# Moving the state turn of the late layers from TensorE to DMA transposes, with per-layer lags for the head and rest work

A Trainium2 kernel in raw Bass, reviewed for correctness before it was run.

## The reference

~~~python
import numpy as np
import jax
import jax.numpy as jnp
def _softmax(x, axis=-1):
    return jax.nn.softmax(x, axis=axis)
def _gelu(x):
    return jax.nn.gelu(x, approximate=True)
def _silu(x):
    return jax.nn.silu(x)
def _sigmoid(x):
    return jax.nn.sigmoid(x)
def _layernorm(x, axis=-1, eps=1e-05):
    m = jnp.mean(x, axis=axis, keepdims=True)
    v = jnp.var(x, axis=axis, keepdims=True)
    return (x - m) / jnp.sqrt(v + eps)
def _scatter_add(tgt, idx, src, axis=0):
    return tgt.at[idx].add(src)
def _segment_sum(src, seg, n):
    return jax.ops.segment_sum(src, seg, n)
kernel_name = 'mk_rec_standalone_d1_rec_r8_596371'
def setup_inputs(seed: int=0):
    np.random.seed(seed)
    _w = jnp.asarray
    def _rec_inputs():
        import jax
        import jax.numpy as jnp
        _rk = jax.random.key(seed)
        r_state = -0.000928989 + 1.00043 * jax.random.normal(jax.random.fold_in(_rk, 1), (2048, 256), jnp.float32)
        r_token = jax.random.randint(jax.random.fold_in(_rk, 2), (2048,), 49, 31986, jnp.int32)
        return (r_state, r_token)
    r_state, r_token = _rec_inputs()
    def _L0_rec_setup():
        import jax, jax.numpy as jnp
        import numpy as np
        VOCAB = 4000
        HIDDEN = 256
        NLAYERS = 6
        BATCH = 512
        key = jax.random.key(seed)
        k1, k2, k3, k4 = jax.random.split(key, 4)
        state = jax.random.normal(k1, (BATCH, HIDDEN), dtype=jnp.float32)
        token = jax.random.randint(k2, (BATCH,), 0, VOCAB, dtype=jnp.int32)
        ih = jax.random.normal(k3, (NLAYERS, VOCAB, HIDDEN), dtype=jnp.float32) * 0.02
        hh = jax.random.normal(k4, (NLAYERS, HIDDEN, HIDDEN), dtype=jnp.float32) * 0.02
        return {'state': state, 'token': token, 'ih': ih, 'hh': hh}
    _L0_rec_all = _L0_rec_setup()
    _L0_rec_in = {k: v for k, v in _L0_rec_all.items() if k in ('ih', 'hh')}
    del _L0_rec_all
    return {'r_state': r_state, 'r_token': r_token, 'L0_rec_ih': _L0_rec_in['ih'], 'L0_rec_hh': _L0_rec_in['hh']}
def reference(r_state, r_token, L0_rec_ih, L0_rec_hh):
    import jax
    import jax.numpy as jnp
    def _L0_rec_ref(state, token, ih, hh):
        import jax, jax.numpy as jnp
        import numpy as np
        VOCAB = 4000
        HIDDEN = 256
        NLAYERS = 6
        BATCH = 512
        n_layers = ih.shape[0]
        for i in range(n_layers):
            gate = ih[i][token]
            state = jnp.tanh(state + jnp.matmul(state, hh[i]) * gate)
        return state
    y = _L0_rec_ref(r_state, r_token, L0_rec_ih, L0_rec_hh)
    return y
_drawn_inputs = setup_inputs
def setup_inputs(seed=0):
    import zlib
    import numpy as np
    out = dict(_drawn_inputs(seed))
    spreads = {}
    factors = {'L0_rec_ih': 3.854, 'L0_rec_hh': 3.835}
    for name, (base, spread) in spreads.items():
        noise = np.random.default_rng([zlib.crc32(name.encode()), seed]).standard_normal(out[name].shape)
        drawn = base * np.exp(spread * noise) if base else spread * noise
        out[name] = jnp.asarray(drawn.astype(out[name].dtype))
    for name, factor in factors.items():
        out[name] = (out[name] * factor).astype(out[name].dtype)
    return out
~~~

## The kernel before

This version passed the check below.

~~~python
import concourse.bass as bass
from concourse import mybir
from contextlib import ExitStack
def gated_recurrence(nc, state_cols, token, gates_first, gates_mid, gates_late, weights, out):
    fp32, fp16 = mybir.dt.float32, mybir.dt.float16
    i32, u32 = mybir.dt.int32, mybir.dt.uint32
    ALU = mybir.AluOpType
    ACT = mybir.ActivationFunctionType
    P = 128
    HID, ROWS = state_cols.shape
    LAYERS = weights.shape[0]
    VOCAB = gates_mid.shape[0]
    TILES = ROWS // P
    PAIR = 2
    PAIRS = TILES // PAIR
    KC = HID // P
    WIDE = PAIR * HID
    CHUNKS = [(0, 1), (1, 3), (3, LAYERS)]
    TABLES = [gates_first, gates_mid, gates_late]
    LAST = LAYERS - 1
    LOOPS = [(1, 3), (3, LAST)]
    LAG = 4
    NU = 8
    PRODUCT_BANK = [q % 2 for q in range(PAIRS)]
    TURNED_BANK = [q % 4 for q in range(PAIRS)]
    POOL_ADDS = {1: (0,), 3: (1, 3, 5, 7), LAST: (0, 2, 4, 6)}
    GATHERED = {1: 4, 2: 2}
    WARM = 9
    AHEAD = 3
    SUM_AT = {1: 0, 2: 1, 3: 2, 4: 3, 5: 4}
    SCALES_AT = {3: (0, 0, 1), 7: (1, 1, LAYERS - 1)}
    HEAD_AT, REST_AT = 4, 5
    SPLIT = LAYERS - 1
    TOP = 14
    STATE_SCALE = float(2 ** 15)
    MANTISSA, BIAS = 23, 127
    def pool_adds(layer):
        since = [first for first in POOL_ADDS if first <= layer]
        return POOL_ADDS[max(since)] if since else ()
    with ExitStack() as ctx:
        def sb(name, shape, dt):
            return ctx.enter_context(nc.sbuf_tensor(name, shape, dt))
        def sem(name):
            return ctx.enter_context(nc.semaphore(name))
        state = sb("state", [P, TILES, HID], fp32)
        first_cols = sb("first_cols", [P, KC, ROWS], fp32)
        head = sb("head", [P, PAIRS, KC, PAIR * P], fp16)
        rest = sb("rest", [P, PAIRS, KC, PAIR * P], fp16)
        gates = sb("gates", [P, TILES, LAYERS, HID], fp32)
        sums = sb("sums", [P, NU, PAIR, HID], fp32)
        w_full = sb("w_full", [P, LAYERS, KC * HID], fp32)
        w_head = sb("w_head", [P, SPLIT, KC * HID], fp16)
        w_rest = sb("w_rest", [P, SPLIT, KC * HID], fp16)
        w_abs = sb("w_abs", [P, KC * HID], fp32)
        w_sum = sb("w_sum", [P, SPLIT], fp32)
        w_total = sb("w_total", [P, SPLIT], fp32)
        w_expo = sb("w_expo", [P, SPLIT], i32)
        w_up = sb("w_up", [P, SPLIT], i32)
        w_down = sb("w_down", [P, SPLIT], i32)
        ones = sb("ones", [P, P], fp32)
        ident = sb("ident", [P, P], fp32)
        tok = sb("tok", [P, TILES], i32)
        wrap = sb("wrap", [P, TILES], fp32)
        tok_wrapped = sb("tok_wrapped", [P, TILES], fp32)
        index = sb("index", [P, TILES], u32)
        products = [ctx.enter_context(nc.psum_tensor(f"products{i}", [P, PAIR, HID], fp32)) for i in range(max(PRODUCT_BANK) + 1)]
        turned = [ctx.enter_context(nc.psum_tensor(f"turned{i}", [P, KC, PAIR * P], fp32)) for i in range(max(TURNED_BANK) + 1)]
        first_rows = ctx.enter_context(nc.psum_tensor("first_rows", [P, PAIR, HID], fp32))
        totals = ctx.enter_context(nc.psum_tensor("totals", [P, P], fp32))
        tok_in = sem("tok_in")
        w_in = [sem(f"w_in{l}") for l in range(LAYERS)]
        cols_in = [sem(f"cols_in{q}") for q in range(PAIRS)]
        rows_ready = sem("rows_ready")
        gates_in = [[sem(f"gates{c}_in{q}") for q in range(PAIRS)] for c in range(len(CHUNKS))]
        ident_zero = sem("ident_zero")
        ident_ready = sem("ident_ready")
        ones_ready = sem("ones_ready")
        index_steps = sem("index_steps")
        scale_steps = sem("scale_steps")
        w_sum_ready = sem("w_sum_ready")
        total_ready = sem("total_ready")
        w_head_ready = sem("w_head_ready")
        w_rest_ready = sem("w_rest_ready")
        product_ready = sem("product_ready")
        gated_ready = sem("gated_ready")
        vector_added = sem("vector_added")
        pool_added = sem("pool_added")
        state_ready = sem("state_ready")
        turned_ready = sem("turned_ready")
        head_ready = sem("head_ready")
        rest_ready = sem("rest_ready")
        stored = sem("stored")
        INDEX_STEPS = 3
        SCALE_STEPS = 4
        def since_bank(banks, q):
            return next(n for n in range(1, PAIRS + 1) if banks[(q - n) % PAIRS] == banks[q])
        def pair_rows(t, q):
            return t[:, PAIR * q:PAIR * (q + 1), :]
        block = ctx.enter_context(nc.Block())
        def w_parts(l):
            cut = bass.ds(l * (KC * HID), KC * HID)
            whole = w_full[:, 1:, :].rearrange("p l n -> p (l n)")[:, cut]
            return (whole, lambda w: w[:, :, :].rearrange("p l n -> p (l n)")[:, cut],
                    w_up[:, :].bitcast(fp32)[:, bass.ds(l, 1)])
        class Layer:
            def __init__(self, at, low):
                self.at, self.low = at, low
            def count(self, per_layer, before):
                return self.at * per_layer + before
            def adds(self, q, pool):
                def made(l, upto=PAIRS):
                    return sum((p in pool_adds(l)) == pool for p in range(upto))
                base = sum(made(l) for l in range(self.low))
                here = made(self.low, q + 1)
                if isinstance(self.at, int):
                    return base + here
                return self.at * made(self.low) + (base - self.low * made(self.low) + here)
        def layers(eng, step):
            step(Layer(0, 0))
            for lo, hi in LOOPS:
                with eng.Fori(lo, hi) as at:
                    step(Layer(at, lo))
            step(Layer(LAST, LAST))
        @block.sync
        def _(sp):
            sp.dma_start(tok[:, :], token.rearrange("(p t) -> p t", t=TILES)).then_inc(tok_in, 16)
            cols_v = state_cols.rearrange("(c k) r -> k c r", c=KC)
            def load_cols(q):
                cols = slice(q * PAIR * P, (q + 1) * PAIR * P)
                sp.dma_start(first_cols[:, :, cols], cols_v[:, :, cols]).then_inc(cols_in[q], 16)
            def load_weights(l):
                sp.dma_start(w_full[:, l, :].rearrange("p (c n) -> p c n", c=KC),
                             weights[l].rearrange("(c p) n -> p c n", c=KC)).then_inc(w_in[l], 16)
            load_cols(0)
            load_weights(0)
            for q in range(1, AHEAD):
                load_cols(q)
            load_weights(1)
            for q in range(AHEAD, PAIRS):
                sp.wait_ge(product_ready, q - AHEAD + 1)
                load_cols(q)
                if q - AHEAD + 2 < LAYERS:
                    load_weights(q - AHEAD + 2)
            out_v = out.rearrange("(p t) h -> p t h", t=TILES)
            for q in range(PAIRS):
                sp.wait_ge(state_ready, LAST * PAIRS + q + 1)
                sp.dma_start(pair_rows(out_v, q), pair_rows(state, q)).then_inc(stored, 16)
            sp.wait_ge(stored, 16 * PAIRS)
        @block.gpsimd
        def _(pool):
            nc.gpsimd.memset(ident[:, :], 0.0).then_inc(ident_zero, 1)
            pool.wait_ge(ident_zero, 1)
            nc.gpsimd.affine_select(out=ident[:, :], in_=ident[:, :], compare_op=ALU.not_equal, fill=1.0,
                                    base=0, pattern=[[-1, P]], channel_multiplier=1).then_inc(ident_ready, 1)
            pool.wait_ge(index_steps, INDEX_STEPS)
            def gather(c, pairs):
                lo, hi = CHUNKS[c]
                for t in range(PAIR * pairs.start, PAIR * pairs.stop):
                    pool.indirect_dma_start(
                        gates[:, t, lo:hi, :].rearrange("p l h -> p (l h)"), None, TABLES[c],
                        bass.IndirectOffsetOnAxis(ap=index[:, t:t + 1], axis=0),
                    ).then_inc(gates_in[c][t // PAIR], 16)
            def add_states(layer):
                for q in pool_adds(layer.low):
                    pool.wait_ge(gated_ready, layer.count(PAIRS, q + 1))
                    nc.gpsimd.tensor_tensor(sums[:, q % NU], sums[:, q % NU], pair_rows(state, q),
                                            ALU.add).then_inc(pool_added, 1)
            gather(0, range(PAIRS))
            for l, pairs in GATHERED.items():
                gather(l, range(pairs))
                add_states(Layer(l, LOOPS[0][0]))
                gather(l, range(pairs, PAIRS))
            with pool.Fori(*LOOPS[1]) as at:
                add_states(Layer(at, LOOPS[1][0]))
            add_states(Layer(LAST, LAST))
        @block.tensor
        def _(pe):
            def product(layer, q):
                bank = products[PRODUCT_BANK[q]]
                if layer.low == 0:
                    pe.wait_ge(cols_in[q], 16)
                    if q == 0:
                        pe.wait_ge(w_in[0], 16)
                else:
                    pe.wait_ge(rest_ready, layer.count(PAIRS, q + 1 - PAIRS))
                if layer.low > 0 and q == 0:
                    pe.wait_ge(w_rest_ready, layer.count(1, 0))
                last_user = since_bank(PRODUCT_BANK, q)
                if layer.low > 0 or q >= last_user:
                    pe.wait_ge(gated_ready, layer.count(PAIRS, q + 1 - last_user))
                for j in range(PAIR):
                    if layer.low == 0:
                        for k in range(KC):
                            cols = (PAIR * q + j) * P
                            last = nc.tensor.matmul(bank[:, j, :], first_cols[:, k, cols:cols + P],
                                                    w_full[:, 0, k * HID:(k + 1) * HID],
                                                    start=(k == 0), stop=(k == KC - 1))
                        continue
                    terms = [(s, w, k) for k in range(KC) for s, w in ((head, w_head), (head, w_rest), (rest, w_head))]
                    for n, (s, w, k) in enumerate(terms):
                        cut = bass.ds((layer.at - 1) * (KC * HID) + k * HID, HID)
                        last = nc.tensor.matmul(bank[:, j, :], s[:, q, k, j * P:(j + 1) * P],
                                                w[:, :, :].rearrange("p l n -> p (l n)")[:, cut],
                                                start=(n == 0), stop=(n == len(terms) - 1))
                last.then_inc(product_ready, 1)
            def turn(layer, q):
                pe.wait_ge(state_ready, layer.count(PAIRS, q + 1))
                last_user = since_bank(TURNED_BANK, q)
                if layer.low > 0 or q >= last_user:
                    pe.wait_ge(rest_ready, layer.count(PAIRS, q + 1 - last_user))
                for j in range(PAIR):
                    for k in range(KC):
                        last = nc.tensor.transpose(turned[TURNED_BANK[q]][:, k, j * P:(j + 1) * P],
                                                   state[:, PAIR * q + j, k * P:(k + 1) * P], ident[:, :])
                last.then_inc(turned_ready, 1)
            def turn_first(q):
                if q >= 1:
                    pe.wait_ge(vector_added, q)
                for j in range(PAIR):
                    for k in range(KC):
                        cols = (PAIR * q + j) * P
                        last = nc.tensor.transpose(first_rows[:, j, k * P:(k + 1) * P],
                                                   first_cols[:, k, cols:cols + P], ident[:, :])
                last.then_inc(rows_ready, 1)
            pe.wait_ge(ones_ready, 1)
            for _ in range(WARM):
                nc.tensor.matmul(totals[:, :], ones[:, :], ones[:, :], start=True, stop=True)
            pe.wait_ge(ident_ready, 1)
            def step(layer):
                for q in range(PAIRS):
                    product(layer, q)
                    if layer.low == 0:
                        turn_first(q)
                    if q >= LAG and layer.low < LAST:
                        turn(layer, q - LAG)
                    elif q < LAG and layer.low > 0:
                        turn(Layer(layer.at - 1, max(layer.low - 1, 0)), PAIRS + q - LAG)
                    if layer.low == 0 and q in SCALES_AT:
                        _, lo, hi = SCALES_AT[q]
                        pe.wait_ge(w_sum_ready, hi)
                        nc.tensor.matmul(totals[:, lo:hi], ones[:, :], w_sum[:, lo:hi],
                                         start=True, stop=True).then_inc(total_ready, 1)
            layers(pe, step)
        @block.scalar
        def _(act):
            def make_head(layer, q):
                act.wait_ge(turned_ready, layer.count(PAIRS, q + 1))
                nc.scalar.activation(head[:, q], turned[TURNED_BANK[q]][:, :, :], ACT.Copy,
                                     scale=STATE_SCALE).then_inc(head_ready, 1)
            def w_make_head(l):
                full, part, up = w_parts(l)
                nc.scalar.activation(part(w_head), full, ACT.Copy, scale=up).then_inc(w_head_ready, 1)
            def new_state(layer, q):
                if q in pool_adds(layer.low):
                    act.wait_ge(pool_added, layer.adds(q, True))
                else:
                    act.wait_ge(vector_added, layer.adds(q, False))
                nc.scalar.activation(pair_rows(state, q), sums[:, q % NU], ACT.Tanh).then_inc(state_ready, 1)
            def step(layer):
                for q in range(PAIRS):
                    if q >= LAG and layer.low < LAST:
                        make_head(layer, q - LAG)
                    elif q < LAG and layer.low > 0:
                        make_head(Layer(layer.at - 1, max(layer.low - 1, 0)), PAIRS + q - LAG)
                    new_state(layer, q)
                    if layer.low == 0 and q in SUM_AT:
                        l = SUM_AT[q]
                        act.wait_ge(w_in[1 + l], 16)
                        if l >= 1:
                            act.wait_ge(w_sum_ready, l)
                        nc.scalar.activation(w_abs[:, :], w_full[:, 1 + l, :], ACT.Abs,
                                             accum_out=w_sum[:, l:l + 1]).then_inc(w_sum_ready, 1)
                    if layer.low < LAST and q == HEAD_AT:
                        act.wait_ge(scale_steps, (1 if layer.low == 0 else 2) * SCALE_STEPS)
                        w_make_head(layer.at)
            layers(act, step)
        @block.vector
        def _(dve):
            nc.vector.memset(ones[:, :], 1.0).then_inc(ones_ready, 1)
            dve.wait_ge(tok_in, 16)
            nc.vector.tensor_scalar(wrap[:, :], tok[:, :], 0.0, float(VOCAB), ALU.is_lt,
                                    ALU.mult).then_inc(index_steps, 1)
            dve.wait_ge(index_steps, 1)
            nc.vector.tensor_tensor(tok_wrapped[:, :], tok[:, :], wrap[:, :], ALU.add).then_inc(index_steps, 1)
            dve.wait_ge(index_steps, 2)
            nc.vector.tensor_scalar(index[:, :], tok_wrapped[:, :], 0.0, float(VOCAB - 1), ALU.max,
                                    ALU.min).then_inc(index_steps, 1)
            def gated(layer, q):
                dve.wait_ge(product_ready, layer.count(PAIRS, q + 1))
                chunk = [c for c, (lo, hi) in enumerate(CHUNKS) if lo <= layer.low < hi][0]
                dve.wait_ge(gates_in[chunk][q], 16 * PAIR)
                if layer.low > 0 or q >= NU:
                    dve.wait_ge(state_ready, layer.count(PAIRS, q + 1 - NU))
                g = gates[:, PAIR * q:PAIR * (q + 1), layer.at, :] if isinstance(layer.at, int) else \
                    gates[:, PAIR * q:PAIR * (q + 1), :, :].rearrange("p t l h -> p t (l h)")[:, :, bass.ds(layer.at * HID, HID)]
                if layer.low == 0:
                    nc.vector.tensor_tensor(sums[:, q % NU], products[PRODUCT_BANK[q]][:, :, :], g,
                                            ALU.mult).then_inc(gated_ready, 1)
                else:
                    down = w_down[:, :].bitcast(fp32)[:, bass.ds(layer.at - 1, 1)]
                    nc.vector.scalar_tensor_tensor(out=sums[:, q % NU], in0=products[PRODUCT_BANK[q]][:, :, :], scalar=down,
                                                   in1=g, op0=ALU.mult, op1=ALU.mult).then_inc(gated_ready, 1)
            def add_state(layer, q):
                dve.wait_ge(gated_ready, layer.count(PAIRS, q + 1))
                if layer.low == 0:
                    dve.wait_ge(rows_ready, q + 1)
                old = first_rows[:, :, :] if layer.low == 0 else pair_rows(state, q)
                nc.vector.tensor_tensor(sums[:, q % NU], sums[:, q % NU], old, ALU.add).then_inc(vector_added, 1)
            def make_rest(layer, q):
                dve.wait_ge(head_ready, layer.count(PAIRS, q + 1))
                nc.vector.scalar_tensor_tensor(out=rest[:, q], in0=turned[TURNED_BANK[q]][:, :, :], scalar=STATE_SCALE,
                                               in1=head[:, q], op0=ALU.mult,
                                               op1=ALU.subtract).then_inc(rest_ready, 1)
            def w_make_rest(l):
                dve.wait_ge(w_head_ready, l + 1)
                full, part, up = w_parts(l)
                nc.vector.scalar_tensor_tensor(out=part(w_rest), in0=full, scalar=up, in1=part(w_head),
                                               op0=ALU.mult, op1=ALU.subtract).then_inc(w_rest_ready, 1)
            REST_LAG = LAG + 1
            def scales(group, lo, hi):
                done = group * SCALE_STEPS
                dve.wait_ge(total_ready, group + 1)
                nc.vector.tensor_scalar(w_total[:, lo:hi], totals[:, lo:hi], 2.0 ** -90, None,
                                        ALU.max).then_inc(scale_steps, 1)
                dve.wait_ge(scale_steps, done + 1)
                nc.vector.tensor_scalar(w_expo[:, lo:hi], w_total[:, lo:hi].bitcast(i32), 0x7F800000, None,
                                        ALU.bitwise_and).then_inc(scale_steps, 1)
                dve.wait_ge(scale_steps, done + 2)
                nc.vector.tensor_scalar(w_up[:, lo:hi], w_expo[:, lo:hi], -1.0,
                                        float((2 * BIAS + TOP) << MANTISSA),
                                        ALU.mult, ALU.add).then_inc(scale_steps, 1)
                nc.vector.tensor_scalar(w_down[:, lo:hi], w_expo[:, lo:hi], -float((TOP + 15) << MANTISSA), None,
                                        ALU.add).then_inc(scale_steps, 1)
            def step(layer):
                for q in range(PAIRS):
                    gated(layer, q)
                    if q >= REST_LAG and layer.low < LAST:
                        make_rest(layer, q - REST_LAG)
                    elif q < REST_LAG and layer.low > 0:
                        make_rest(Layer(layer.at - 1, max(layer.low - 1, 0)), PAIRS + q - REST_LAG)
                    if q not in pool_adds(layer.low):
                        add_state(layer, q)
                    if layer.low == 0 and q in SCALES_AT:
                        scales(*SCALES_AT[q])
                    if layer.low < LAST and q == REST_AT:
                        w_make_rest(layer.at)
            layers(dve, step)
def kernel(**inputs):
    import numpy as _np
    import concourse.bacc as _bacc
    from concourse import mybir as _mybir
    from concourse.bass_utils import run_bass_kernel_spmd as _run
    state = _np.asarray(inputs["r_state"])
    token = _np.asarray(inputs["r_token"])
    ih = _np.asarray(inputs["L0_rec_ih"])
    hh = _np.asarray(inputs["L0_rec_hh"])
    rows, hid = state.shape
    layers, vocab, _ = ih.shape
    def together(lo, hi):
        return ih[lo:hi].transpose(1, 0, 2).reshape(vocab, (hi - lo) * hid)
    host = {
        "state_cols": state.reshape(128, rows // 128, hid).transpose(2, 1, 0).reshape(hid, rows),
        "token": token,
        "gates_first": together(0, 1),
        "gates_mid": together(1, 3),
        "gates_late": together(3, layers),
        "weights": hh,
    }
    nc = _bacc.Bacc("TRN2", target_bir_lowering=False, num_devices=1)
    arrays, args = {}, []
    for name, a in host.items():
        a = _np.ascontiguousarray(a)
        arrays[f"in_{name}"] = a
        args.append(nc.dram_tensor(f"in_{name}", a.shape, _mybir.dt.from_np(a.dtype), kind="ExternalInput").ap())
    args.append(nc.dram_tensor("out_0", (rows, hid), _mybir.dt.float32, kind="ExternalOutput").ap())
    gated_recurrence(nc, *args)
    r = _run(nc, [arrays], core_ids=[0])
    return r.results[0]["out_0"]
~~~

## The change

The kernel runs a six-layer gated tanh recurrence and splits each new state into an fp16 head and rest for the next layer's matmuls. For layers 3 and 4 the change builds the split in row layout straight from `state` and lets `dma_start_transpose` on the sync queue produce `split_cols`, which frees TensorE from fp32 transposes and the engines from PSUM reads. Layers 0 to 2 keep the TensorE turn. A generator `due` issues each engine's delayed work with a lag chosen by how the layer is turned, so that the DMA layers can start their head and rest sooner, and layers 3 to 5 are unrolled.

~~~diff
--- before.py
+++ after.py
@@ -17,14 +17,17 @@
     WIDE = PAIR * HID
     CHUNKS = [(0, 1), (1, 3), (3, LAYERS)]
     TABLES = [gates_first, gates_mid, gates_late]
     LAST = LAYERS - 1
-    LOOPS = [(1, 3), (3, LAST)]
-    LAG = 4
+    LOOP = (1, 3)
+    DMA_TURNS = 3
+    TURN_LAG = (4, None)
+    HEAD_LAG = (4, 1)
+    REST_LAG = (5, 3)
     NU = 8
     PRODUCT_BANK = [q % 2 for q in range(PAIRS)]
     TURNED_BANK = [q % 4 for q in range(PAIRS)]
-    POOL_ADDS = {1: (0,), 3: (1, 3, 5, 7), LAST: (0, 2, 4, 6)}
+    POOL_ADDS = {1: (0,), 3: (0, 1, 3, 4, 5, 7), LAST: (0, 2, 4, 6)}
     GATHERED = {1: 4, 2: 2}
     WARM = 9
     AHEAD = 3
     SUM_AT = {1: 0, 2: 1, 3: 2, 4: 3, 5: 4}
@@ -43,10 +46,10 @@
         def sem(name):
             return ctx.enter_context(nc.semaphore(name))
         state = sb("state", [P, TILES, HID], fp32)
         first_cols = sb("first_cols", [P, KC, ROWS], fp32)
-        head = sb("head", [P, PAIRS, KC, PAIR * P], fp16)
-        rest = sb("rest", [P, PAIRS, KC, PAIR * P], fp16)
+        split_cols = sb("split_cols", [P, PAIRS, 2, PAIR, KC, P], fp16)
+        split_rows = sb("split_rows", [P, PAIRS, 2, PAIR, HID], fp16)
         gates = sb("gates", [P, TILES, LAYERS, HID], fp32)
         sums = sb("sums", [P, NU, PAIR, HID], fp32)
         w_full = sb("w_full", [P, LAYERS, KC * HID], fp32)
         w_head = sb("w_head", [P, SPLIT, KC * HID], fp16)
@@ -63,9 +66,9 @@
         wrap = sb("wrap", [P, TILES], fp32)
         tok_wrapped = sb("tok_wrapped", [P, TILES], fp32)
         index = sb("index", [P, TILES], u32)
         products = [ctx.enter_context(nc.psum_tensor(f"products{i}", [P, PAIR, HID], fp32)) for i in range(max(PRODUCT_BANK) + 1)]
-        turned = [ctx.enter_context(nc.psum_tensor(f"turned{i}", [P, KC, PAIR * P], fp32)) for i in range(max(TURNED_BANK) + 1)]
+        turned = [ctx.enter_context(nc.psum_tensor(f"turned{i}", [P, PAIR, KC, P], fp32)) for i in range(max(TURNED_BANK) + 1)]
         first_rows = ctx.enter_context(nc.psum_tensor("first_rows", [P, PAIR, HID], fp32))
         totals = ctx.enter_context(nc.psum_tensor("totals", [P, P], fp32))
         tok_in = sem("tok_in")
         w_in = [sem(f"w_in{l}") for l in range(LAYERS)]
@@ -86,8 +89,9 @@
         vector_added = sem("vector_added")
         pool_added = sem("pool_added")
         state_ready = sem("state_ready")
         turned_ready = sem("turned_ready")
+        turned_in = [sem(f"turned{q}_in") for q in range(PAIRS)]
         head_ready = sem("head_ready")
         rest_ready = sem("rest_ready")
         stored = sem("stored")
         INDEX_STEPS = 3
@@ -95,8 +99,19 @@
         def since_bank(banks, q):
             return next(n for n in range(1, PAIRS + 1) if banks[(q - n) % PAIRS] == banks[q])
         def pair_rows(t, q):
             return t[:, PAIR * q:PAIR * (q + 1), :]
+        def by_dma(l):
+            return int(l >= DMA_TURNS)
+        def due(layer, q, lags):
+            lag = lags[by_dma(layer.low)]
+            if layer.low < LAST and lag is not None and q >= lag:
+                yield layer, q - lag
+            if layer.low > 0:
+                before = Layer(layer.at - 1, max(layer.low - 1, 0))
+                lag = lags[by_dma(before.low)]
+                if lag is not None and q < lag:
+                    yield before, PAIRS + q - lag
         block = ctx.enter_context(nc.Block())
         def w_parts(l):
             cut = bass.ds(l * (KC * HID), KC * HID)
             whole = w_full[:, 1:, :].rearrange("p l n -> p (l n)")[:, cut]
@@ -115,13 +130,15 @@
                 if isinstance(self.at, int):
                     return base + here
                 return self.at * made(self.low) + (base - self.low * made(self.low) + here)
         def layers(eng, step):
-            step(Layer(0, 0))
-            for lo, hi in LOOPS:
-                with eng.Fori(lo, hi) as at:
-                    step(Layer(at, lo))
-            step(Layer(LAST, LAST))
+            lo, hi = LOOP
+            for l in range(lo):
+                step(Layer(l, l))
+            with eng.Fori(lo, hi) as at:
+                step(Layer(at, lo))
+            for l in range(hi, LAYERS):
+                step(Layer(l, l))
         @block.sync
         def _(sp):
             sp.dma_start(tok[:, :], token.rearrange("(p t) -> p t", t=TILES)).then_inc(tok_in, 16)
             cols_v = state_cols.rearrange("(c k) r -> k c r", c=KC)
@@ -140,8 +157,13 @@
                 sp.wait_ge(product_ready, q - AHEAD + 1)
                 load_cols(q)
                 if q - AHEAD + 2 < LAYERS:
                     load_weights(q - AHEAD + 2)
+            for l in range(DMA_TURNS, LAST):
+                for q in range(PAIRS):
+                    sp.wait_ge(rest_ready, l * PAIRS + q + 1)
+                    sp.dma_start_transpose(split_cols[:, q].rearrange("p s j k r -> p (s j k) r"),
+                                           split_rows[:, q].rearrange("p s j n -> p (s j n)")).then_inc(turned_in[q], 16)
             out_v = out.rearrange("(p t) h -> p t h", t=TILES)
             for q in range(PAIRS):
                 sp.wait_ge(state_ready, LAST * PAIRS + q + 1)
                 sp.dma_start(pair_rows(out_v, q), pair_rows(state, q)).then_inc(stored, 16)
@@ -167,21 +189,22 @@
                                             ALU.add).then_inc(pool_added, 1)
             gather(0, range(PAIRS))
             for l, pairs in GATHERED.items():
                 gather(l, range(pairs))
-                add_states(Layer(l, LOOPS[0][0]))
+                add_states(Layer(l, LOOP[0]))
                 gather(l, range(pairs, PAIRS))
-            with pool.Fori(*LOOPS[1]) as at:
-                add_states(Layer(at, LOOPS[1][0]))
-            add_states(Layer(LAST, LAST))
+            for l in range(LOOP[1], LAYERS):
+                add_states(Layer(l, l))
         @block.tensor
         def _(pe):
             def product(layer, q):
                 bank = products[PRODUCT_BANK[q]]
                 if layer.low == 0:
                     pe.wait_ge(cols_in[q], 16)
                     if q == 0:
                         pe.wait_ge(w_in[0], 16)
+                elif by_dma(layer.low - 1):
+                    pe.wait_ge(turned_in[q], 16 * (layer.at - DMA_TURNS))
                 else:
                     pe.wait_ge(rest_ready, layer.count(PAIRS, q + 1 - PAIRS))
                 if layer.low > 0 and q == 0:
                     pe.wait_ge(w_rest_ready, layer.count(1, 0))
@@ -195,12 +218,12 @@
                             last = nc.tensor.matmul(bank[:, j, :], first_cols[:, k, cols:cols + P],
                                                     w_full[:, 0, k * HID:(k + 1) * HID],
                                                     start=(k == 0), stop=(k == KC - 1))
                         continue
-                    terms = [(s, w, k) for k in range(KC) for s, w in ((head, w_head), (head, w_rest), (rest, w_head))]
+                    terms = [(s, w, k) for k in range(KC) for s, w in ((0, w_head), (0, w_rest), (1, w_head))]
                     for n, (s, w, k) in enumerate(terms):
                         cut = bass.ds((layer.at - 1) * (KC * HID) + k * HID, HID)
-                        last = nc.tensor.matmul(bank[:, j, :], s[:, q, k, j * P:(j + 1) * P],
+                        last = nc.tensor.matmul(bank[:, j, :], split_cols[:, q, s, j, k, :],
                                                 w[:, :, :].rearrange("p l n -> p (l n)")[:, cut],
                                                 start=(n == 0), stop=(n == len(terms) - 1))
                 last.then_inc(product_ready, 1)
             def turn(layer, q):
@@ -209,9 +232,9 @@
                 if layer.low > 0 or q >= last_user:
                     pe.wait_ge(rest_ready, layer.count(PAIRS, q + 1 - last_user))
                 for j in range(PAIR):
                     for k in range(KC):
-                        last = nc.tensor.transpose(turned[TURNED_BANK[q]][:, k, j * P:(j + 1) * P],
+                        last = nc.tensor.transpose(turned[TURNED_BANK[q]][:, j, k, :],
                                                    state[:, PAIR * q + j, k * P:(k + 1) * P], ident[:, :])
                 last.then_inc(turned_ready, 1)
             def turn_first(q):
                 if q >= 1:
@@ -230,12 +253,10 @@
                 for q in range(PAIRS):
                     product(layer, q)
                     if layer.low == 0:
                         turn_first(q)
-                    if q >= LAG and layer.low < LAST:
-                        turn(layer, q - LAG)
-                    elif q < LAG and layer.low > 0:
-                        turn(Layer(layer.at - 1, max(layer.low - 1, 0)), PAIRS + q - LAG)
+                    for of, pair in due(layer, q, TURN_LAG):
+                        turn(of, pair)
                     if layer.low == 0 and q in SCALES_AT:
                         _, lo, hi = SCALES_AT[q]
                         pe.wait_ge(w_sum_ready, hi)
                         nc.tensor.matmul(totals[:, lo:hi], ones[:, :], w_sum[:, lo:hi],
@@ -243,11 +264,15 @@
             layers(pe, step)
         @block.scalar
         def _(act):
             def make_head(layer, q):
-                act.wait_ge(turned_ready, layer.count(PAIRS, q + 1))
-                nc.scalar.activation(head[:, q], turned[TURNED_BANK[q]][:, :, :], ACT.Copy,
-                                     scale=STATE_SCALE).then_inc(head_ready, 1)
+                if by_dma(layer.low):
+                    act.wait_ge(state_ready, layer.count(PAIRS, q + 1))
+                    whole, part = pair_rows(state, q), split_rows[:, q, 0]
+                else:
+                    act.wait_ge(turned_ready, layer.count(PAIRS, q + 1))
+                    whole, part = turned[TURNED_BANK[q]][:, :, :, :], split_cols[:, q, 0]
+                nc.scalar.activation(part, whole, ACT.Copy, scale=STATE_SCALE).then_inc(head_ready, 1)
             def w_make_head(l):
                 full, part, up = w_parts(l)
                 nc.scalar.activation(part(w_head), full, ACT.Copy, scale=up).then_inc(w_head_ready, 1)
             def new_state(layer, q):
@@ -257,12 +282,10 @@
                     act.wait_ge(vector_added, layer.adds(q, False))
                 nc.scalar.activation(pair_rows(state, q), sums[:, q % NU], ACT.Tanh).then_inc(state_ready, 1)
             def step(layer):
                 for q in range(PAIRS):
-                    if q >= LAG and layer.low < LAST:
-                        make_head(layer, q - LAG)
-                    elif q < LAG and layer.low > 0:
-                        make_head(Layer(layer.at - 1, max(layer.low - 1, 0)), PAIRS + q - LAG)
+                    for of, pair in due(layer, q, HEAD_LAG):
+                        make_head(of, pair)
                     new_state(layer, q)
                     if layer.low == 0 and q in SUM_AT:
                         l = SUM_AT[q]
                         act.wait_ge(w_in[1 + l], 16)
@@ -307,17 +330,17 @@
                 old = first_rows[:, :, :] if layer.low == 0 else pair_rows(state, q)
                 nc.vector.tensor_tensor(sums[:, q % NU], sums[:, q % NU], old, ALU.add).then_inc(vector_added, 1)
             def make_rest(layer, q):
                 dve.wait_ge(head_ready, layer.count(PAIRS, q + 1))
-                nc.vector.scalar_tensor_tensor(out=rest[:, q], in0=turned[TURNED_BANK[q]][:, :, :], scalar=STATE_SCALE,
-                                               in1=head[:, q], op0=ALU.mult,
-                                               op1=ALU.subtract).then_inc(rest_ready, 1)
+                whole, parts = (pair_rows(state, q), split_rows) if by_dma(layer.low) else \
+                    (turned[TURNED_BANK[q]][:, :, :, :], split_cols)
+                nc.vector.scalar_tensor_tensor(out=parts[:, q, 1], in0=whole, scalar=STATE_SCALE, in1=parts[:, q, 0],
+                                               op0=ALU.mult, op1=ALU.subtract).then_inc(rest_ready, 1)
             def w_make_rest(l):
                 dve.wait_ge(w_head_ready, l + 1)
                 full, part, up = w_parts(l)
                 nc.vector.scalar_tensor_tensor(out=part(w_rest), in0=full, scalar=up, in1=part(w_head),
                                                op0=ALU.mult, op1=ALU.subtract).then_inc(w_rest_ready, 1)
-            REST_LAG = LAG + 1
             def scales(group, lo, hi):
                 done = group * SCALE_STEPS
                 dve.wait_ge(total_ready, group + 1)
                 nc.vector.tensor_scalar(w_total[:, lo:hi], totals[:, lo:hi], 2.0 ** -90, None,
@@ -333,12 +356,10 @@
                                         ALU.add).then_inc(scale_steps, 1)
             def step(layer):
                 for q in range(PAIRS):
                     gated(layer, q)
-                    if q >= REST_LAG and layer.low < LAST:
-                        make_rest(layer, q - REST_LAG)
-                    elif q < REST_LAG and layer.low > 0:
-                        make_rest(Layer(layer.at - 1, max(layer.low - 1, 0)), PAIRS + q - REST_LAG)
+                    for of, pair in due(layer, q, REST_LAG):
+                        make_rest(of, pair)
                     if q not in pool_adds(layer.low):
                         add_state(layer, q)
                     if layer.low == 0 and q in SCALES_AT:
                         scales(*SCALES_AT[q])
~~~

## The check

The check is the build for the chip, then a run in the instruction-level simulator with its race detector on. The run must end, and the outputs must be finite and agree with the reference within bounds. The ways it can end:

A. it passes
B. a data race: two accesses to the same memory (SBUF, PSUM or DRAM) that nothing orders, a PSUM bank conflict among them
C. a semaphore race: a wait that different increments can meet, or an increment or clear that is not ordered with a wait and can change what the wait sees
D. deadlock or hang: instructions wait on each other for ever, whether the build finds the cycle, the simulator stops, or the run times out
E. NaN or inf turns up in an output or on the way
F. wrong values: finite, but they differ from the reference by more than the check allows
G. a read of memory that was never written or still holds another tile's data, or an access out of bounds
H. the build refuses the kernel: no space, an operand or instruction that the hardware rules do not allow, or a check of the builder such as low-precision accumulation
I. the chip stops the program with an error

## The review, before the run

**Least trusted place: the switch from layer 2 (lag 4/5) to layer 3 (lag 1/3).** `head_ready` and `rest_ready` are still waited on as `layer.count(PAIRS, q + 1)`, which assumes increments arrive in (layer, pair) order. `due` yields `layer, q - lag` before `before, PAIRS + q - lag`, so the two layers interleave.

ACT in step 3, with `HEAD_LAG = (4, 1)`:
- q=0: head(2,4), increment 21.
- q=1: head(3,0) = 22, head(2,5) = 23.
- q=2: head(3,1) = 24, head(2,6) = 25.
- q=3: head(3,2) = 26, head(2,7) = 27.
- q=4: head(3,3) = 28; in order from here.

DVE in step 3, with `REST_LAG = (5, 3)` and `dve.wait_ge(head_ready, layer.count(PAIRS, q + 1))`:
- q=2: rest(2,5) waits for 22. That is head(3,0); head(2,5) is 23.
- q=3: rest(3,0) waits for 25, so the following rest(2,6) is covered although its own wait is only 23.
- q=4: rest(3,1) waits for 26, then rest(2,7) waits for 24. head(2,7) is 27, so it is uncovered.

Other orderings for rest(2,5):
- gated(3,2) waits for `state_ready` 19 and `product_ready` 27.
- product(3,2) follows turn(2,5) on PE, which knows ACT only up to new_state(2,5).
- Pool's adds are not waited on by DVE.

Nothing orders ACT's write of `split_cols[:, 5, 0]` before DVE's read `in1=parts[:, q, 0]`. Both engines may also read `turned[1]` together. The Trainium skill's PSUM page counts ScalarE and VectorE reads of one bank and quadrant as a collision. Pair 7 has the same hole on `turned[3]`, and product(3,7) can read head(2,7) unordered.

**`rest_ready` has the same disorder.** rest(3,0) = 23, rest(2,6) = 24, rest(3,1) = 25, rest(2,7) = 26. product(3,6) waits for 23 and product(3,7) for 24, both too early. They are rescued by `gated_ready` 29 and 30, since gated(3,4) and gated(3,5) come later on DVE than those rests. SP's waits of 25+q are late enough.

**Checked and safe**
- Layers 3→4 and 4→5: both use the same lag, so counts are in order again (rest(3,5) = 30, rest(4,0) = 33).
- `turned_in[q]`: 16 after layer 3 and 32 after layer 4, matching `16 * (layer.at - DMA_TURNS)`. The second DMA follows product(4,q), which consumed the first.
- DMA overwriting `split_cols[:, q]`: rest(3,q) depends on product(3,q), so its reader is done.
- `split_rows` reuse: head(4,q) follows product(4,q), which waited for the transpose.
- `state`: new_state(4,q) follows gated(4,q) and product(4,q), after rest(3,q).
- Turned banks: turn(2,7) waits for `rest_ready` 20, which is rest(2,3).
- Pool and vector add counts: `adds` sums `pool_adds` by layer; layers 3 and 4 have six Pool and two vector adds, and the Pool loop is unrolled to match.
- Deadlock: walking step 3, every awaited count is reached by work already issuable (25 needs turn(2,6), 27 needs turn(2,7)). SP's order follows `rest_ready`.
- Space: about 206,000 bytes per partition against roughly 208 KiB (212,992 bytes). PSUM uses 2+4+1+1 = 8 banks.
- Layout: `(s j k)` blocks of 128 match `(s j n)` with n = k·128 + p, and the matmul indexes `split_cols[:, q, s, j, k, :]`.
- DMA transpose: fp16, 128 partitions, SBUF destination, one HWDGE stream, all within the limits on the Trainium skill's DMA page. The builder's acceptance of the 3-D output remains a small doubt.
- Numerics: the same split and scales as before.

If timing were kind the values might still be right, but the accesses remain unordered.

A 8%, B 80%, C 2%, D 2%, E 0.5%, F 3%, G 0.5%, H 3.5%, I 0.5%.

Forecast: B

## The result

The version failed with a data race.

~~~text
PsumBankConflict: PSUM bank conflict (core 0): DVE READ(turned1) and the earlier Activation READ(turned1) both use PSUM bank 3, partitions 0-31, and nothing orders them: the earlier instruction is Activation instruction #56 and engine DVE is only synchronized with Activation instructions through #55. Two engines may not access one 2048-byte PSUM bank within the same 32-partition quadrant at the same time, reads included and whether or not their bytes overlap (here partitions 0-127 on Activation and 0-127 on DVE): the bank is one single-ported RAM per partition and the hardware does not arbitrate. On trn2 the NEFF runs to completion and NRT reports TRAINIUM_NC_ERROR_TYPE_PSUM_COLLISION (NRT_EXEC_COMPLETED_WITH_ERR, code 1004), a colliding read can return corrupted data and a colliding Activation or DVE write is mostly dropped; measured for every pairing of a PE write, an Activation read or write and a DVE read or write in one block, clean across quadrants and across banks. Order the two with a semaphore wait, or put them on different banks. (neuron-cc's scheduler fences such pairs, in a pass concourse does not run; Tile serializes the accesses to each PSUM bank.)
Prior Instruction I-1171 : ACT Activation wait:S[turned_ready]>=22 out=[dt.float16@split_cols_set+5120:[[8192, 128], [1, 512]]] in=[dt.float32@turned1_set:[[512, 128], [1, 512]], 0, 32768, 0] func=ActivationFunctionType.Copy  update:S[head_ready]++1
Current Instruction I-1541 : DVE TensorScalarPtr wait:S[head_ready]>=22 out=[dt.float16@split_cols_set+5632:[[8192, 128], [1, 512]]] in=[dt.float32@turned1_set:[[512, 128], [1, 512]], 32768, dt.float16@split_cols_set+5120:[[8192, 128], [1, 512]]] op0=AluOpType.mult reverse0=False op1=AluOpType.subtract reverse1=False apply_transpose=False is_tensor_scalar_addr=False is_scalar_tensor_tensor=True is_tensor_tensor_scan=False negate_second_output=False  update:S[rest_ready]++1
~~~

## The repair

A later version passed the same check. Against the failing version:

~~~diff
--- before.py
+++ after.py
@@ -93,6 +93,8 @@
         turned_in = [sem(f"turned{q}_in") for q in range(PAIRS)]
         head_ready = sem("head_ready")
         rest_ready = sem("rest_ready")
+        head_rows_ready = sem("head_rows_ready")
+        rest_rows_ready = sem("rest_rows_ready")
         stored = sem("stored")
         INDEX_STEPS = 3
         SCALE_STEPS = 4
@@ -160,7 +162,7 @@
                     load_weights(q - AHEAD + 2)
             for l in range(DMA_TURNS, LAST):
                 for q in range(PAIRS):
-                    sp.wait_ge(rest_ready, l * PAIRS + q + 1)
+                    sp.wait_ge(rest_rows_ready, (l - DMA_TURNS) * PAIRS + q + 1)
                     sp.dma_start_transpose(split_cols[:, q].rearrange("p s j k r -> p (s j k) r"),
                                            split_rows[:, q].rearrange("p s j n -> p (s j n)")).then_inc(turned_in[q], 16)
             out_v = out.rearrange("(p t) h -> p t h", t=TILES)
@@ -267,11 +269,12 @@
             def make_head(layer, q):
                 if by_dma(layer.low):
                     act.wait_ge(state_ready, layer.count(PAIRS, q + 1))
-                    whole, part = pair_rows(state, q), split_rows[:, q, 0]
+                    nc.scalar.activation(split_rows[:, q, 0], pair_rows(state, q), ACT.Copy,
+                                         scale=STATE_SCALE).then_inc(head_rows_ready, 1)
                 else:
                     act.wait_ge(turned_ready, layer.count(PAIRS, q + 1))
-                    whole, part = turned[TURNED_BANK[q]][:, :, :, :], split_cols[:, q, 0]
-                nc.scalar.activation(part, whole, ACT.Copy, scale=STATE_SCALE).then_inc(head_ready, 1)
+                    nc.scalar.activation(split_cols[:, q, 0], turned[TURNED_BANK[q]][:, :, :, :], ACT.Copy,
+                                         scale=STATE_SCALE).then_inc(head_ready, 1)
             def w_make_head(l):
                 full, part, up = w_parts(l)
                 nc.scalar.activation(part(w_head), full, ACT.Copy, scale=up).then_inc(w_head_ready, 1)
@@ -330,11 +333,16 @@
                 old = first_rows[:, :, :] if layer.low == 0 else pair_rows(state, q)
                 nc.vector.tensor_tensor(sums[:, q % NU], sums[:, q % NU], old, ALU.add).then_inc(vector_added, 1)
             def make_rest(layer, q):
-                dve.wait_ge(head_ready, layer.count(PAIRS, q + 1))
-                whole, parts = (pair_rows(state, q), split_rows) if by_dma(layer.low) else \
-                    (turned[TURNED_BANK[q]][:, :, :, :], split_cols)
-                nc.vector.scalar_tensor_tensor(out=parts[:, q, 1], in0=whole, scalar=STATE_SCALE, in1=parts[:, q, 0],
-                                               op0=ALU.mult, op1=ALU.subtract).then_inc(rest_ready, 1)
+                if by_dma(layer.low):
+                    dve.wait_ge(head_rows_ready, (layer.at - DMA_TURNS) * PAIRS + q + 1)
+                    nc.vector.scalar_tensor_tensor(out=split_rows[:, q, 1], in0=pair_rows(state, q), scalar=STATE_SCALE,
+                                                   in1=split_rows[:, q, 0], op0=ALU.mult,
+                                                   op1=ALU.subtract).then_inc(rest_rows_ready, 1)
+                else:
+                    dve.wait_ge(head_ready, layer.count(PAIRS, q + 1))
+                    nc.vector.scalar_tensor_tensor(out=split_cols[:, q, 1], in0=turned[TURNED_BANK[q]][:, :, :, :],
+                                                   scalar=STATE_SCALE, in1=split_cols[:, q, 0], op0=ALU.mult,
+                                                   op1=ALU.subtract).then_inc(rest_ready, 1)
             def w_make_rest(l):
                 dve.wait_ge(w_head_ready, l + 1)
                 full, part, up = w_parts(l)
~~~

## Which parts matter

Each of these was run through the same check:

- only the part of the repair at lines 96 to 96 (from `stored = sem("stored")`) of the failing version: failed with a data race, as before
- the repair without its part at lines 163 to 163 (from `sp.wait_ge(rest_ready, l * PAIRS + q + 1)`) of the failing version: deadlocked ("DeadlockException: Deadlock detected! / simulate(): machine quiescent with 27 timeline(s) still parked — deadlock: /   core 0 I-1207: parked on SemWait { wait: SyncWait { sync_type: semaphore, id: 152, ant_name: Some("pool_added"), wait_mode: sem_ge_imm, wait_value: Some(9), wait_reg: None }, receive_overhead_ns: 8 }")
- the repair without its part at lines 270 to 274 (from `whole, part = pair_rows(state, q), split_rows[:, q, 0]`) of the failing version: failed with a data race, as before
- the repair without its part at lines 333 to 337 (from `dve.wait_ge(head_ready, layer.count(PAIRS, q + 1))`) of the failing version: deadlocked ("DeadlockException: Deadlock detected! / simulate(): machine quiescent with 31 timeline(s) still parked — deadlock: /   core 0 I-1189: parked on SemWait { wait: SyncWait { sync_type: semaphore, id: 152, ant_name: Some("pool_added"), wait_mode: sem_ge_imm, wait_value: Some(6), wait_reg: None }, receive_overhead_ns: 8 }")

## Why

**The fault.** `head_ready` and `rest_ready` are single counters that both kinds of turn increment. Every wait on them assumes increments arrive in (layer, pair) order. In `make_rest` the wait is `dve.wait_ge(head_ready, layer.count(PAIRS, q + 1))`.

The change gives the two kinds different lags, `HEAD_LAG = (4, 1)` and `REST_LAG = (5, 3)`. `due` yields `layer, q - lag` before `before, PAIRS + q - lag`. Where layer 3 (DMA) follows layer 2 (PSUM), the two layers' heads therefore interleave.

Counting ACT's increments of `head_ready`:
- Layers 0 and 1 give 16, and heads (2,0) to (2,3) during step 2 give 20.
- Step 3, q=0: head(2,4) is 21.
- Step 3, q=1: head(3,0) is 22, then head(2,5) is 23.

In step 3 at q=2, DVE issues rest(2,5), which waits for 2·8 + 6 = 22. Head(3,0) meets that value, although the data needed comes from head(2,5).

The message fits this count:
- The DVE instruction waits `S[head_ready]>=22`, and the Activation waits `S[turned_ready]>=22`.
- The Activation writes `split_cols_set+5120`. Each pair takes 1024 elements, so this is pair 5.
- Pair 5 uses `turned1`, since 5 % 4 = 1.
- DVE is synchronized through Activation #55 and the conflict is with #56. Head(3,0) and head(2,5) are adjacent in ACT's order.

The checker named the two reads of one PSUM bank. The same two instructions also show an unordered write and read: the Activation's output `split_cols_set+5120` is the DVE instruction's last input.

**The repair.** Row heads now count on `head_rows_ready` and row rests on `rest_rows_ready`. `head_ready` then counts only layers 0 to 2, whose lag is constant, so its order is (layer, pair) again and 22 means head(2,5). This is a cure: DVE waits for the very instruction that writes its operand and reads the bank first.

**What the part runs decide.**
- The declarations alone fail as before.
- Without the `make_head` part, row heads still increment `head_ready`, and the race returns as before. Taking the row heads off that counter is what removes the reported race.
- Without the `make_rest` part, `head_ready` ends at 24. The row rest(3,0), at q=3 of DVE's step 3, waits for 25 and never passes. gated(3,4) comes later on DVE, so Pool's add for pair 4 never runs. ACT's new_state(3,4) then waits for `pool_added` 2 + 4 = 6, the printed value.
- Without the sync part, SP's first transpose waits for `rest_ready` 25, but that counter now stops at 24. PE's product(4,0) then lacks `turned_in[0]`, so gated(4,0) on DVE and the Pool add behind it do not run. ACT's new_state(4,0) waits for `pool_added` 2 + 6 + 1 = 9, the printed value.

The sync and `make_rest` parts are thus needed because the increments moved; the runs do not show that they remove the race by themselves.

**Not settled.** No run separates `head_rows_ready` from `rest_rows_ready`. `rest_ready` was out of order too: rest(3,0) is 23 and rest(2,6) is 24, while product(3,6) waits for 23. `gated_ready` 29 covers that case by reading, so splitting only the head counter might have been enough (not run). The two deadlock chains are read from the code; each run printed one parked instruction.

## On a chip

Yes, it could do harm: the Trainium skill's PSUM page reports that ScalarE and VectorE reads overlapping in one bank and quadrant raise `PSUM_COLLISION` with status 1004 and mostly return wrong data. From the code, DVE could also read `split_cols[:, 5, 0]` before ACT has written the new head. Whether the accesses overlap in time on a chip was not run.

## The review in hindsight

The review was right and named both the place and the instruction pair. The deciding step was numbering ACT's increments in step 3 across the layer 2 to layer 3 boundary: "q=1: head(3,0) = 22, head(2,5) = 23". It then set this against DVE's wait: "rest(2,5) waits for 22. That is head(3,0); head(2,5) is 23." The tool's message shows the same wait value, the same pair and the same bank.

It also looked for another ordering through `state_ready`, `product_ready`, PE and Pool's adds before concluding that none existed. It named the shared read of `turned[1]` as a collision, which is what the checker reported. It marked the builder's acceptance of the 3-D transpose output as a doubt; the later version, which keeps that call, passed. No real flaw appears in the deciding argument.

## What to carry to other kernels

A counting semaphore identifies an instruction only if increments arrive in the order that the wait's arithmetic assumes. When a change gives two kinds of work different lags but leaves them on one counter, number the increments one by one across the trip where one kind hands over to the other. Giving each kind its own counter can restore the meaning of the wait if each kind's own increments arrive in that order, but every waiter must move with the increments: here two partial moves deadlocked. Two engines that only read one PSUM bank within the same 32-partition quadrant still need an order between them.
